# A change to a kernel

A Trainium2 kernel in raw Bass. Each change is traced through the code before it is run; then its result is given, and at the end why.

## The inputs

From the reference program:

~~~python
kernel_name = 'mk_xattn_ffn_d1_seqx_r8_c887e4'
~~~

The reference program's inputs, by name, type and shape:

~~~text
x: float32 [8, 256, 256]
ctx_2048: float32 [8, 1601, 256]
L0_xattn_context_lens: int32 [1]
L0_xattn_Wq: float32 [256, 256]
L0_xattn_bq: float32 [256]
L0_xattn_gq: float32 [256]
L0_xattn_Wk: float32 [256, 256]
L0_xattn_bk: float32 [256]
L0_xattn_gk: float32 [256]
L0_xattn_Wv: float32 [256, 256]
L0_xattn_bv: float32 [256]
L0_xattn_Wk_img: float32 [256, 256]
L0_xattn_bk_img: float32 [256]
L0_xattn_gk_img: float32 [256]
L0_xattn_Wv_img: float32 [256, 256]
L0_xattn_bv_img: float32 [256]
L0_xattn_Wo: float32 [256, 256]
L0_xattn_bo: float32 [256]
L0_ffn_gate_weight: float32 [64, 256]
L0_ffn_inv_mapping: int32 [8, 8]
L0_ffn_mask_up_W: float32 [8, 256, 8]
L0_ffn_gate_W: float32 [8, 176, 256]
L0_ffn_gate_qa: float32 [8, 8, 8, 256]
L0_ffn_gate_qb: float32 [8, 8, 176, 8]
L0_ffn_gate_scale: float32 [8, 176]
L0_ffn_up_W: float32 [8, 176, 256]
L0_ffn_up_qa: float32 [8, 8, 8, 256]
L0_ffn_up_qb: float32 [8, 8, 176, 8]
L0_ffn_up_scale: float32 [8, 176]
L0_ffn_down_W: float32 [8, 256, 176]
L0_ffn_down_qa: float32 [8, 8, 8, 176]
L0_ffn_down_qb: float32 [8, 8, 256, 8]
L0_ffn_down_scale: float32 [8, 256]
L0_ffn_sh_gate_W: float32 [352, 256]
L0_ffn_sh_up_W: float32 [352, 256]
L0_ffn_sh_down_W: float32 [256, 352]
~~~

## The kernel

This version passes the check below. Parts that the changes do not touch are left out, as marked.

~~~python
from contextlib import ExitStack
import numpy as np
import concourse.bass as bass
from concourse import mybir
F32 = mybir.dt.float32
BF16 = mybir.dt.bfloat16
I32 = mybir.dt.int32
ALU = mybir.AluOpType
ACT = mybir.ActivationFunctionType
AX = mybir.AxisListType.X
P = 128
B, SQ, D = 8, 256, 256
HEADS, HD = 16, 16
IMG, CTX = 257, 1601
TXT = CTX - IMG
NT_ALL = -(-CTX // P)
NT_SHORT = 4
SHORT_LEN = NT_SHORT * P - IMG
MIXED = IMG // P
S_ALL = NT_ALL + 1
QT = SQ // P
TOK = B * SQ
NTOK = TOK // P
SPLIT = 6 * HD
EXTRA = P - SPLIT
# ... lines 26 to 28 left out
EXPERTS, SLOTS, RANK, TOPK = 8, 8, 8, 6
INTER, SHARED = 176, 352
I2 = INTER - P
E_ALL = EXPERTS * SLOTS
CH = 512
NCH = TOK // CH
CT = CH // P
EPS_LN, EPS_RMS = 1e-5, 1e-6
MAGIC = 0x5F3759DF
W1C = 4 * P
# ... lines 39 to 46 stand in the diff
    "sg_done", "h_done", "d_full", "dw_done", "y_full", "y_done",
)
class Chain:
    def __init__(self, eng, sem):
        self.eng, self.sem, self.n = eng, sem, 0
    def did(self, ins):
        ins.then_inc(self.sem, 1)
        self.n += 1
        return self.n
    def need(self, n):
        self.eng.wait_ge(self.sem, n)
    def link(self, ins):
        self.need(self.did(ins))
def clear(nc, sems):
    with nc.Block() as block:
        @block.gpsimd
        def _(pool):
            for s in sems:
                pool.sem_clear(s)
def rsqrt(dve, c, y, v, t):
# ... lines 67 to 73 stand in the diff
def spread(ap, at, n):
    ap = ap.unsqueeze(at)
    shape = list(ap.shape)
    shape[at] = n
    return ap.broadcast_to(shape)
def attention(nc, g, NT, tag):
    S = NT + 1
    chunks = [list(range(c, min(c + 4, NT))) for c in range(0, NT, 4)]
    NC = len(chunks)
    kind = [0 if k < MIXED else 1 if k == MIXED else 2 for k in range(NT)]
    W = NT * P
    bank, x1 = g["bank"], g["x1"]
    with ExitStack() as ctx:
        def sb(n, s, d=F32):
            return ctx.enter_context(nc.sbuf_tensor(f"{n}_{tag}", s, d))
        sems = []
        def sem(n):
            sems.append(g["sems"][n])
            return sems[-1]
        PREFETCH = int(NT == NT_SHORT)
        double = lambda n, s, d=F32: [sb(f"{n}_{j}", s, d) for j in range(1 + PREFETCH)]
        KT = double("KT", [P, HEADS, W], BF16)
        QX = double("QX", [P, HEADS, SQ], BF16)
        Vx = double("Vx", [P, S, HEADS, 2 * HD])
        Kst = sb("Kst", [P, 4 * HEADS, SPLIT], BF16)
        Qst = sb("Qst", [P, QT * HEADS, SPLIT], BF16)
        M6 = sb("M6", [P, QT * HEADS, EXTRA], BF16)
        KV = sb("KV", [P, NT, 2 * D])
        xn = sb("xn", [P, QT, D])
# ... lines 103 to 111 stand in the diff
        mx = sb("mx", [P, QT * HEADS, 2])
        mxt = sb("mxt", [P, QT * HEADS, NC])
        PT = sb("PT", [P, 1 + PREFETCH, GRP, 4, SQ])
        PB = PT.shape[1]
        ctxT = (double("ctxT", [P, S, 2, P]) if PREFETCH else
                [PT[:].rearrange("p a i k n -> p (a i k n)")[:, 0:S * 2 * P].rearrange("p (s k n) -> p s k n", s=S, k=2)])
        Osb = sb("Osb", [P, 2 * SQ])
        rden = sb("rden", [P, 4, GRP])
        att = sb("att", [P, QT, D]) if NT == NT_SHORT else xn
        at1 = sb("at1", [P, QT, GRP, HD])
        at2 = sb("at2", [P, QT, GRP, HD])
        attT = sb("attT", [P, 2, SQ]) if NT == NT_SHORT else xnT
# ... lines 124 to 129 stand in the diff
            flag = sctx.enter_context(nc.sbuf_tensor(f"flag_{tag}", [P, 1], F32))
            with nc.Block() as block:
                @block.sync
                def _(sp):
                    sp.dma_start(krow[SPLIT:P, :], g["key_rows"][:, 0:W]).then_inc(loaded, 16)
                    if PREFETCH:
                        sp.dma_start(ctxT[0][:], g["ctxT"][0, :, 0:S * 2 * P].rearrange("p (s k n) -> p s k n", s=S, k=2)
                                     ).then_inc(ctx_once, 16)
                        sp.wait_ge(ctx_once, 16)
# ... lines 139 to 160 stand in the diff
                                                    g["vmask"][:, s:s + 1], None, ALU.add))
                    c.did(dve.scalar_tensor_tensor(kz[:], g["is_txt"][:, 0:NT], flag[:, 0:1],
                                                   g["is_img"][:, 0:NT], ALU.mult, ALU.add))
# ... lines 164 to 178 stand in the diff
        m5_full, m5_free = sem("bank5_full"), sem("bank5_free")
# ... lines 180 to 193 stand in the diff
            if j >= 2:
                eng.wait_ge(free[j % 2], j // 2)
            return bank(6 + j % 2)
        def see(eng, u):
            j = at[u]
            eng.wait_ge(full[j % 2], j // 2 + 1)
            return bank(6 + j % 2)
        def copied(eng, u):
            j = at[u]
            eng.wait_ge(free[j % 2], j // 2 + 1)
        def load_keys(sp, b, par):
            sp.dma_start(ctxT[par][:, :, :, :], g["ctxT"][bass.ds(b, 1), :, 0:S * 2 * P]
                         .rearrange("o p (s k n) -> p (o s) k n", s=S, k=2)).then_inc(ctx_in, 16)
        def parts_of(ci):
            n = QT if ci < 0 else len(chunks[ci])
            st = Qst if ci < 0 else Kst
            src = (q[:] if ci < 0 else KV[:, chunks[ci][0]:chunks[ci][0] + n, 0:D]).rearrange("p t (h d) -> p t h d", d=HD)
            rows = st[:, 0:n * HEADS, :].rearrange("p a (j d) -> p a j d", d=HD)
            return n, src, lambda j: rows[:, :, j, :].rearrange("p (t h) d -> p t h d", h=HEADS)
        def step(front=None, back=None, ahead=None):
            if front:
                fb, fp = front
            if back:
                bb, bp = back
            with nc.Block() as block:
                @block.sync
                def _(sp):
# ... lines 221 to 227 left out
                    if loads:
                        sp.wait_ge(ctx_in, 16 * loads)
                @block.gpsimd
                def _(pool):
                    if not front:
                        return
                    cp = lambda o, i: pool.tensor_scalar(o, i, 1.0, 0.0, ALU.mult, ALU.add)
                    for k in range(NT):
                        copied(pool, ("kv", k))
                        v = KV[:, k, D:2 * D].rearrange("p (h d) -> p h d", d=HD)
                        for s in ([k] if k < MIXED else [k, k + 1] if k == MIXED else [k + 1]):
                            pool.tensor_scalar(Vx[fp][:, s, :, 0:HD], v, g["vmask"][:, s:s + 1], 0.0, ALU.mult, ALU.add)
# ... lines 240 to 248 stand in the diff
                def _(act):
                    def square(i, src):
# ... lines 251 to 272 stand in the diff
                        act.activation(KT[fp][0:SPLIT, 2 * hp:2 * hp + 2, ci * 4 * P:ci * 4 * P + w],
                                       see(act, u).bitcast(BF16)[0:SPLIT, 0:2 * w].rearrange("p (h n) -> p h n", h=2),
                                       ACT.Copy).then_inc(free[at[u] % 2], 1)
                    def exponentials(n):
                        unit, i = n // GRP, n % GRP
                        ci = unit % NC
                        if i == 0 and unit >= PB:
                            act.wait_ge(p_used, unit - PB + 1)
                        act.wait_ge(st_full, n + 1)
                        w = len(chunks[ci]) * SQ
                        act.activation(PT[:, unit % PB, i, 0:len(chunks[ci]), :].rearrange("p k n -> p (k n)"),
                                       g["pair"](n % 2)[:, 0:w], ACT.Exp).then_inc(st_free, 1)
                    def copy_sums(gr):
                        act.wait_ge(p_used, (gr + 1) * NC)
                        if gr:
                            act.wait_ge(m5_full, gr)
                        act.activation(Osb[:], bank(4), ACT.Copy).then_inc(o_copied, 1)
                    def exponential_units(lo, hi):
                        for n in range(lo * NC, hi * NC):
                            exponentials(n)
                            if n % (GRP * NC) == 1 and n > GRP * NC:
                                copy_sums(n // (GRP * NC) - 1)
# ... lines 295 to 310 stand in the diff
                        exponential_units(10, 12)
                    if front:
                        first_parts(0)
                    if back:
                        exponential_units(12, 16)
                        copy_sums(3)
                    if front:
                        for ci in range(NC):
                            if ci:
                                first_parts(ci)
                            for hp in range(HEADS // 2):
                                key_rows(ci, hp)
                        o = see(act, ("mt",)).bitcast(BF16)
                        for i in range(2):
                            act.activation(QX[fp][SPLIT:P, i:HEADS:GRP, :],
                                           o[EXTRA * i:EXTRA * (i + 1), :].rearrange("p (a n) -> p a n", a=GRP), ACT.Copy)
                @block.vector
# ... lines 328 to 354 stand in the diff
                        rsqrt(dve, c, rs[:], ms[:], tmp[:])
                        c.did(dve.tensor_scalar(rs[:, 0:QT], rs[:, 0:QT], float(HD) ** -0.5, None, ALU.mult))
                        c.link(dve.tensor_tensor(rs[:, QT:QT + NT], rs[:, QT:QT + NT], kz[:], ALU.mult))
                        for i in range(QT):
                            ins = dve.scalar_tensor_tensor(q[:, i, :], q[:, i, :], rs[:, i:i + 1], g["gq"][:],
                                                           ALU.mult, ALU.mult)
                        ins.then_inc(qn_done, 1)
                        for k in range(NT):
                            ins = dve.scalar_tensor_tensor(KV[:, k, 0:D], KV[:, k, 0:D], rs[:, QT + k:QT + k + 1],
                                                           g["gk"][:, kind[k], :], ALU.mult, ALU.mult)
                        ins.then_inc(kn_done, 1)
# ... lines 366 to 376 stand in the diff
                        u = ("qt", hq)
                        dve.tensor_copy(QX[fp][0:SPLIT, 4 * hq:4 * hq + 4, :],
# ... lines 379 to 399 stand in the diff
                            dst = M6[:, :, 1 + j:5 + j:3]
                            ins = dve.tensor_copy(dst, mx[:])
                            c.link(ins) if j < 2 else ins.then_inc(m_done, 1)
                            if j < 2:
                                c.link(dve.tensor_tensor(mx[:], mx[:], dst, ALU.subtract))
                        o = see(dve, ("mt",)).bitcast(BF16)
                        for i in range(2, GRP):
                            ins = dve.tensor_copy(QX[fp][SPLIT:P, i:HEADS:GRP, :],
                                                  o[EXTRA * i:EXTRA * (i + 1), :].rearrange("p (a n) -> p a n", a=GRP))
                        ins.then_inc(free[at[("mt",)] % 2], 1)
# ... lines 410 to 423 left out
                        c.did(dve.tensor_tensor(xs, xs, spread(g["bo"][:], 1, QT), ALU.add))
# ... lines 425 to 427 left out
                    def output():
                        xs = x1[:, bass.ds(bb * QT, QT), :]
                        dve.wait_ge(m5_full, 6)
                        dve.tensor_tensor(xs, bank(5).rearrange("p (t n) -> p t n", t=QT), xs, ALU.add).then_inc(m5_free, 1)
# ... lines 432 to 469 left out
                def _(pe):
                    def project_keys(k):
                        o = take(pe, ("kv", k))
                        todo = [(s, w, kk) for s, w in ([(k, 0)] if k < MIXED else [(k, 0), (k + 1, 1)] if k == MIXED else
                                                        [(k + 1, 1)]) for kk in range(2)]
                        for n, (s, w, kk) in enumerate(todo):
                            ins = pe.matmul(o, ctxT[fp][:, s, kk, :], g["wkv"][:, w, kk, :],
                                            start=(n == 0), stop=(n == len(todo) - 1))
                        ins.then_inc(full[at[("kv", k)] % 2], 1)
                    def query_columns():
                        pe.wait_ge(xn_done, 1)
                        o = take(pe, ("xn",))
                        for k in range(2):
                            for i in range(QT):
                                ins = pe.transpose(o[:, k * SQ + i * P:k * SQ + (i + 1) * P], xn[:, i, k * P:(k + 1) * P], idf[:])
                        ins.then_inc(full[at[("xn",)] % 2], 1)
                    def project_queries():
                        o = take(pe, ("q",))
                        copied(pe, ("xn",))
                        for i in range(QT):
                            for k in range(2):
                                ins = pe.matmul(o[:, i * D:(i + 1) * D], xnT[:, k, i * P:(i + 1) * P], g["wq"][:, k, :],
# ... lines 492 to 499 stand in the diff
                        o = take(pe, u).bitcast(BF16)
                        for i in range(4):
                            for kk in range(QT):
                                ins = pe.transpose(o[0:SPLIT, (i * QT + kk) * P:(i * QT + kk + 1) * P],
                                                   Qst[:, kk * HEADS + 4 * hq + i, :], idb[:])
                        ins.then_inc(full[at[u] % 2], 1)
                    def key_rows(ci, hp):
                        n = len(chunks[ci])
                        u = ("kt", ci, hp)
                        o = take(pe, u).bitcast(BF16)
                        for i in range(2):
                            for kk in range(n):
                                ins = pe.transpose(o[0:SPLIT, (i * n + kk) * P:(i * n + kk + 1) * P],
                                                   Kst[:, kk * HEADS + 2 * hp + i, :], idb[:])
# ... lines 514 to 526 stand in the diff
                        for a in range(GRP):
                            for qt in range(QT):
                                ins = pe.transpose(o[:, (a * QT + qt) * P:(a * QT + qt + 1) * P],
                                                   M6[:, qt * HEADS + GRP * a:qt * HEADS + GRP * (a + 1), :]
                                                   .rearrange("p h e -> p (h e)"), idb[:])
                        ins.then_inc(full[at[("mt",)] % 2], 1)
                    def scores(n):
                        unit, i = n // GRP, n % GRP
                        h = unit // NC * GRP + i
                        if n >= 2:
                            pe.wait_ge(st_free, n - 1)
                        for kk, k in enumerate(chunks[unit % NC]):
                            ins = pe.matmul(g["pair"](n % 2)[:, kk * SQ:(kk + 1) * SQ],
# ... lines 540 to 562 left out
                    def score_units(lo, hi):
                        for n in range(lo * NC, hi * NC):
                            scores(n)
                            if n % GRP == 1 and n > GRP:
                                values(n // GRP - 1)
                            if n % (GRP * NC) == 3 and n > GRP * NC:
                                sums_to_tokens(n // (GRP * NC) - 1)
                    def output_rows():
                        pe.wait_ge(att_done, HEADS // GRP)
# ... lines 572 to 577 left out
                    def output():
                        pe.wait_ge(m5_free, 5)
                        for i in range(QT):
                            for k in range(2):
                                ins = pe.matmul(bank(5)[:, i * D:(i + 1) * D], attT[:, k, i * P:(i + 1) * P], g["wo"][:, k, :],
                                                start=(k == 0), stop=(k == 1))
                        ins.then_inc(m5_full, 1)
                    if front:
                        if PREFETCH == 0:
                            pe.wait_ge(ctx_in, 16)
# ... lines 588 to 611 stand in the diff
                        three_parts(-1)
                        for hq in range(2):
                            query_rows(hq)
                    if back:
                        score_units(12, 14)
                    if front:
                        for hq in range(2, HEADS // 4):
                            query_rows(hq)
                    if back:
                        score_units(14, 16)
                        values(HEADS // GRP * NC - 1)
                    for ci in range(NC if front else 0):
# ... lines 624 to 644 left out
        if PREFETCH:
            step(front=(0, 0), ahead=(1, 1))
            clear(nc, sems)
            with nc.Fori(0, B // 2 - 1) as pair:
                b = pair * 2
                step(front=(b + 1, 1), back=(b, 0), ahead=(b + 2, 0))
                clear(nc, sems)
                step(front=(b + 2, 0), back=(b + 1, 1), ahead=(b + 3, 1))
                clear(nc, sems)
            step(front=(B - 1, 1), back=(B - 2, 0))
            clear(nc, sems)
            step(back=(B - 1, 1))
            clear(nc, sems)
        else:
            with nc.Fori(0, B) as b:
                step(front=(b, 0))
                clear(nc, sems)
                step(back=(b, 0))
                clear(nc, sems)
def routing(nc, g, ctx0):
    bank, x1, xT = g["bank"], g["x1"], g["xT"]
    with ExitStack() as ctx:
        def sb(n, s, d=F32):
            return ctx.enter_context(nc.sbuf_tensor(n, s, d))
        sems = []
        def sem(n):
            sems.append(g["sems"][n])
            return sems[-1]
        bn = sb("r_bn", [P, CT, 6])
        mv = sb("r_mv", [P, CT, 2])
# ... lines 675 to 677 left out
        xn = sb("r_xn", [P, CT, D])
# ... lines 679 to 696 left out
        w_in, dvc = sem("r_w_in"), sem("r_dvc")
        with nc.Block() as block:
            @block.sync
            def _(sp):
# ... lines 701 to 703 left out
            def _(dve):
# ... lines 705 to 709 left out
        clear(nc, sems)
        pe_s, ac = sem("r_pe"), sem("r_ac")
        xn_d, xT_d, e_in, wd_d = sem("r_xn"), sem("r_xT"), sem("r_exp_in"), sem("r_wd")
        wdT_d, pk_d, wT_d, out_d = sem("r_wdT"), sem("r_packed"), sem("r_wT"), sem("r_out")
        with nc.Fori(0, NCH) as ch:
            with nc.Block() as block:
                @block.vector
                def _(dve):
                    c = Chain(dve, dvc)
                    xin = lambda i: x1[:, bass.ds(ch * CT + i, 1), :].rearrange("p o d -> p (o d)")
# ... lines 720 to 738 left out
                    dve.tensor_tensor(sc_, lg, m1[:].broadcast_to([P, CT, E_ALL]), ALU.subtract).then_inc(e_in, 1)
# ... lines 740 to 749 left out
                    dve.tensor_tensor(left[:], sc[:], left[:], ALU.subtract).then_inc(wd_d, 1)
# ... lines 751 to 757 left out
                    dve.tensor_tensor(fm[:], fm[:], m8[:].broadcast_to([P, CT * EXPERTS, SLOTS]),
                                      ALU.subtract).then_inc(e_in, 1)
# ... lines 760 to 764 left out
                    dve.tensor_tensor(pk[:].rearrange("p t (e k) -> p t e k", k=SLOTS),
                                      fm[:].rearrange("p (t e) k -> p t e k", t=CT),
                                      s8[:].rearrange("p (t e) o -> p t e o", t=CT).broadcast_to([P, CT, EXPERTS, SLOTS]),
                                      ALU.mult).then_inc(pk_d, 1)
# ... lines 769 to 774 left out
                    dve.tensor_tensor(parts[:, 2, :], left_w[:], parts[:, 1, :], ALU.subtract).then_inc(wT_d, 1)
                @block.scalar
                def _(act):
# ... lines 778 to 784 left out
                def _(pe):
# ... lines 786 to 810 left out
                def _(sp):
                    sp.wait_ge(wT_d, 1)
                    sp.dma_start(g["w_dram"][0:E_ALL, bass.ds(ch * CH, CH)], wTs[:]).then_inc(out_d, 16)
# ... lines 814 to 818 left out
            clear(nc, sems)
def experts(nc, g):
    bank, x1, xT = g["bank"], g["x1"], g["xT"]
    with ExitStack() as ctx:
        def sb(n, s, d=F32):
            return ctx.enter_context(nc.sbuf_tensor(n, s, d))
        sems = []
        def sem(n):
            sems.append(g["sems"][n])
            return sems[-1]
# ... lines 829 to 840 left out
        part = sb("part", [P, W1C], BF16)
# ... lines 842 to 849 left out
        w_in = [sem("w_in_a"), sem("w_in_b")]
        sh_in, dvc = sem("sh_in"), sem("e_dvc")
        wm_full, wm_read, wm_done, q_done = sem("wm_full"), sem("wm_read"), sem("wm_done"), sem("qb_done")
        a_full, aw_done, g_full = sem("a_full"), sem("aw_done"), sem("g_full")
        sg_done, h_done = sem("sg_done"), sem("h_done")
        d_full, dw_done, y_full, y_done = sem("d_full"), sem("dw_done"), sem("y_full"), sem("y_done")
        def load(sp, f, j):
# ... lines 857 to 863 left out
            for s in range(2):
                sp.dma_start(WB[j][s * E_ALL:(s + 1) * E_ALL, :],
                             spread(g["w_dram"][bass.ds(f * SLOTS, SLOTS), :], 1, RANK)).then_inc(w_in[j], 16)
# ... lines 867 to 872 left out
        with nc.Block() as block:
            @block.sync
            def _(sp):
# ... lines 876 to 883 left out
            def _(pool):
# ... lines 885 to 888 left out
            def _(pe):
# ... lines 890 to 915 left out
            def _(act):
# ... lines 917 to 923 left out
            def _(dve):
# ... lines 925 to 931 left out
                for ch in range(NCH):
# ... lines 933 to 936 left out
                    dve.tensor_tensor(xs, xs, g["pair"](3), ALU.add).then_inc(y_done, 1)
        clear(nc, sems)
        with nc.Block() as block:
            @block.sync
            def _(sp):
                load(sp, 0, 0)
                sp.wait_ge(w_in[0], LOADS)
        clear(nc, sems)
# ... lines 945 to 948 left out
        with nc.Fori(0, EXPERTS // 2) as pair:
            with nc.Block() as block:
                @block.sync
                def _(sp):
# ... lines 953 to 959 left out
                def _(pool):
                    for j in range(2):
# ... lines 962 to 964 left out
                        pool.tensor_tensor(QB[j][:], QB[j][:], QS[j][:], ALU.mult).then_inc(q_done, 1)
                        pool.wait_ge(q_done, 2 * j + 1)
                        pool.tensor_tensor(DW[j][64:P, 1, :], DW[j][64:P, 1, :], DS[j][64:P, :], ALU.mult).then_inc(q_done, 1)
                @block.tensor
                def _(pe):
# ... lines 970 to 1039 left out
                def _(act):
# ... lines 1041 to 1047 left out
                def _(dve):
# ... lines 1049 to 1066 left out
                    def hidden(n):
                        dve.wait_ge(sg_done, 2 * n + 1)
                        dve.tensor_tensor(hh[n % 2][:, 0, :], out_bank(n, U), sg[:, 0, :], ALU.mult).then_inc(h_done, 1)
                        dve.wait_ge(sg_done, 2 * n + 2)
                        dve.tensor_tensor(hh[n % 2][0:I2, 1, :], out_bank(n, BOTH)[64:64 + I2, :], sg[64:64 + I2, 1, :],
                                          ALU.mult).then_inc(h_done, 1)
                    def weigh_down(n):
                        dve.wait_ge(d_full, n + 1)
                        dve.tensor_tensor(hh[n % 2][64:P, 1, :], bank(A)[64:P, :],
                                          WB[n // NCH][64:P, n % NCH * CH:(n % NCH + 1) * CH], ALU.mult).then_inc(dw_done, 1)
                    def add(n, half):
# ... lines 1078 to 1107 left out
            clear(nc, sems)
def build(nc, a, out):
    g = dict(a)
    with ExitStack() as ctx:
        def sb(n, s, d=F32):
            return ctx.enter_context(nc.sbuf_tensor(n, s, d))
        psum = ctx.enter_context(nc.psum_tensor("psum", [P, 8, 512], F32))
        g["bank"] = lambda n: psum[:, n, :]
        g["pair"] = lambda n: psum[:, 2 * n:2 * n + 2, :].rearrange("p a n -> p (a n)")
        g["w_dram"] = nc.dram_tensor("w_dram", (E_ALL + SLOTS, TOK), F32).ap()
        g["wp_dram"] = nc.dram_tensor("wp_dram", (EXPERTS + 1, 3, SLOTS, TOK), BF16).ap()
        g["sems"] = {n: ctx.enter_context(nc.semaphore(n)) for n in SEMAPHORES}
# ... lines 1120 to 1126 stand in the diff
            bq, gq, bo = ab("bq", [P, D]), ab("gq", [P, D]), ab("bo", [P, D])
            bkv, gk = ab("bkv", [P, 3, 2 * D]), ab("gk", [P, 3, D])
            vmask, is_img, is_txt = ab("vmask", [P, S_ALL]), ab("is_img", [P, NT_ALL]), ab("is_txt", [P, NT_ALL])
            ln, isfew = ab("ln", [P, 1], I32), ab("isfew", [P, 1], I32)
            lf, lg = ab("lf", [P, 1]), ab("lg", [P, 1])
            pairs = [(idf[:], a["ident"]), (row[:], a["row_no"]), (wq[:], a["wqT"]), (wkv[:], a["wkvT"]), (wo[:], a["woT"]),
# ... lines 1133 to 1145 stand in the diff
                    sp.dma_start(bkv[0:1, 1, :], a["bkv"][0:1]).then_inc(stored, 16)
                    sp.dma_start(gk[0:1, 1, :], a["gk"][0:1]).then_inc(stored, 16)
# ... lines 1148 to 1162 stand in the diff
                attention(nc, g, NT_SHORT, "few")
            with nc.Else():
                attention(nc, g, NT_ALL, "all")
        with ExitStack() as ectx:
            g["xT"] = ectx.enter_context(nc.sbuf_tensor("xT", [P, 2, TOK], F32))
            g["sums"] = ectx.enter_context(nc.sbuf_tensor("sums", [P, NTOK, EXPERTS], F32))
            routing(nc, g, ctx)
            experts(nc, g)
        with nc.Block() as block:
            @block.sync
            def _(sp):
                sp.dma_start(out.rearrange("b (t p) d -> p (b t) d", p=P), g["x1"][:]).then_inc(stored, 16)
                sp.wait_ge(stored, 16)
def lay_out(i):
# ... lines 1177 to 1182 left out
    for k in range(NT_ALL):
        part = c[:, :, k * P:(k + 1) * P]
# ... lines 1185 to 1190 left out
    L = "L0_xattn_"
    o["wqT"], o["woT"] = halves(f(L + "Wq")), halves(f(L + "Wo"))
    wkv = np.stack([np.concatenate([f(L + "Wk_img"), f(L + "Wv_img")], 1), np.concatenate([f(L + "Wk"), f(L + "Wv")], 1)])
# ... lines 1194 to 1222 left out
    for t, (a, _) in enumerate(TERMS):
# ... lines 1224 to 1260 left out
~~~

## The check

Each version is built for the chip and then run in the instruction-level simulator with its race detector on. The run must end, and the outputs must be finite and agree with the reference within bounds. A version can fail by a data race, a semaphore race, a deadlock, NaN or inf, wrong values, a read of memory that it has not written, or a refusal by the build. The simulator fills memory that was never written with NaN and refuses most reads of bytes that still belong to an earlier tile.

## Change 1, to the kernel above

~~~diff
--- before.py
+++ after.py
@@ -39,8 +39,8 @@
 TERMS = ((0, 0), (0, 1), (0, 2), (1, 0), (1, 1), (2, 0))
 SH_T = [(0, P), (P, P), (2 * P, SHARED - 2 * P)]
 SEMAPHORES = (
-    "dvc", "acc", "loaded", "ctx_once", "bank6_full", "bank7_full", "bank6_free", "bank7_free", "ctx_in",
-    "xn_done", "kn_done", "qn_done", "k1_done", "k2_done", "k3_done", "r1_done", "r2_done",
+    "dvc", "acc", "loaded", "ctx_once", "v_zero", "mask_ready", "bank6_full", "bank7_full", "bank6_free", "bank7_free", "ctx_in",
+    "xn_done", "kn_done", "qn_done", "max_full", "max_free", "k1_done", "k2_done", "k3_done", "r1_done", "r2_done",
     "m_done", "bank5_full", "bank5_free", "st_full", "st_free", "p_used", "o_copied", "att_done", "r_w_in",
     "r_dvc", "r_pe", "r_ac", "r_xn", "r_xT", "r_exp_in", "r_wd", "r_wdT", "r_packed", "r_wT", "r_out", "w_in_a",
     "w_in_b", "sh_in", "e_dvc", "wm_full", "wm_read", "wm_done", "qb_done", "a_full", "aw_done", "g_full",
@@ -67,7 +67,7 @@
     vi, yi = v.bitcast(I32), y.bitcast(I32)
     c.link(dve.tensor_scalar(yi, vi, 1, None, ALU.logical_shift_right))
     c.link(dve.tensor_scalar(yi, yi, -1.0, float(MAGIC), ALU.mult, ALU.add))
-    for _ in range(4):
+    for _ in range(3):
         c.link(dve.scalar_tensor_tensor(t, v, -0.5, y, ALU.mult, ALU.mult))
         c.link(dve.tensor_tensor(t, t, y, ALU.mult))
         c.link(dve.scalar_tensor_tensor(y, t, 1.5, y, ALU.add, ALU.mult))
@@ -103,9 +103,7 @@
         xnT = sb("xnT", [P, 2, SQ])
         q = sb("q", [P, QT, D])
         junk = sb("junk", [P, D])
-        bn = sb("bn", [P, QT, 6])
-        mv = sb("mv", [P, QT, 2])
-        vr, rx, tx = [sb(n, [P, QT]) for n in ("vr", "rx", "tx")]
+        ln_b = sb("ln_b", [P, QT, 2])
         ms = sb("ms", [P, QT + NT])
         rs = sb("rs", [P, QT + NT])
         tmp = sb("tmp", [P, QT + NT])
@@ -124,6 +122,7 @@
         kz = sb("kz", [P, NT])
         idf, idb = g["idf"], g["idb"]
         dvc, acc, loaded, ctx_once = sem("dvc"), sem("acc"), sem("loaded"), sem("ctx_once")
+        v_zero, mask_ready = sem("v_zero"), sem("mask_ready")
         with ExitStack() as sctx:
             krow = KV[:].rearrange("p k n -> p (k n)")[:, 0:W]
             lenf = sctx.enter_context(nc.sbuf_tensor(f"lenf_{tag}", [P, 1], F32))
@@ -139,22 +138,29 @@
                 @block.scalar
                 def _(act):
                     act.wait_ge(loaded, 16)
+                    if PREFETCH:
+                        act.wait_ge(mask_ready, 1)
+                        act.activation(KT[1][SPLIT:P, :, :], spread(krow[SPLIT:P, :], 1, HEADS), ACT.Copy)
                 @block.tensor
                 def _(pe):
                     pe.wait_ge(loaded, 16)
                 @block.gpsimd
                 def _(pool):
+                    for t in Vx:
+                        ins = pool.memset(t[:], 0.0)
+                    ins.then_inc(v_zero, 1)
                     pool.wait_ge(loaded, 16)
                 @block.vector
                 def _(dve):
                     c = Chain(dve, dvc)
-                    for t in QX + [M6] + Vx:
+                    for t in QX + [M6]:
                         c.did(dve.memset(t[:], 0.0))
                     c.link(dve.tensor_copy(lenf[:], g["len"][:]))
                     c.link(dve.tensor_scalar(flag[:], lenf[:], 1.0, None, ALU.is_ge))
                     c.did(dve.memset(M6[:, :, 0:1], 1.0))
                     for t in QX:
                         c.did(dve.memset(t[SPLIT:SPLIT + 1, :, :], 1.0))
+                    dve.wait_ge(v_zero, 1)
                     for t in Vx:
                         for s in range(S):
                             c.did(dve.tensor_scalar(t[:, s, :, HD:2 * HD], t[:, s, :, HD:2 * HD],
@@ -164,15 +170,16 @@
                     dve.wait_ge(loaded, 16)
                     m = krow[SPLIT:SPLIT + 1, :]
                     c.link(dve.tensor_scalar(m, m, lenf[SPLIT:SPLIT + 1, 0:1], NEG, ALU.is_ge, ALU.mult))
-                    c.link(dve.tensor_scalar(m, m, flag[SPLIT:SPLIT + 1, 0:1], None, ALU.mult))
-                    for t in KT:
-                        c.link(dve.tensor_copy(t[SPLIT:P, :, :], spread(krow[SPLIT:P, :], 1, HEADS)))
+                    dve.tensor_scalar(m, m, flag[SPLIT:SPLIT + 1, 0:1], None, ALU.mult).then_inc(mask_ready, 1)
+                    dve.wait_ge(mask_ready, 1)
+                    dve.tensor_copy(KT[0][SPLIT:P, :, :], spread(krow[SPLIT:P, :], 1, HEADS))
             clear(nc, sems)
         full = [sem("bank6_full"), sem("bank7_full")]
         free = [sem("bank6_free"), sem("bank7_free")]
         ctx_in = sem("ctx_in")
         xn_done = sem("xn_done")
         kn_done, qn_done = sem("kn_done"), sem("qn_done")
+        max_full, max_free = sem("max_full"), sem("max_free")
         k1_done, k2_done, k3_done = sem("k1_done"), sem("k2_done"), sem("k3_done")
         r1_done, r2_done = sem("r1_done"), sem("r2_done")
         m_done = sem("m_done")
@@ -180,14 +187,8 @@
         st_full, st_free = sem("st_full"), sem("st_free")
         p_used, o_copied = sem("p_used"), sem("o_copied")
         att_done = sem("att_done")
-        uses = [("kv", k) for k in range(NT)] + [("xn",), ("q",)] + [("qt", hq) for hq in range(HEADS // 4)]
-        for ci in range(NC):
-            for hp in range(HEADS // 2 + 1):
-                if hp < HEADS // 2:
-                    uses += [("kt", ci, hp)]
-                if hp:
-                    uses += [("max", h, qt, ci) for h in (2 * hp - 2, 2 * hp - 1) for qt in range(QT)]
-        uses += [("mt",)]
+        uses = [("xn",), ("q",)] + [("kv", k) for k in range(NT)] + [("qt", hq) for hq in range(HEADS // 4)]
+        uses += [("kt", ci, hp) for ci in range(NC) for hp in range(HEADS // 2)] + [("mt",)]
         at = {u: j for j, u in enumerate(uses)}
         def take(eng, u):
             j = at[u]
@@ -240,9 +241,9 @@
                     for ci in range(-1, NC):
                         n, src, part = parts_of(ci)
                         pool.wait_ge(r1_done, ci + 2)
-                        for j in ([1, 4] if ci < 0 else [3, 4]):
-                            ins = cp(part(j), src)
-                        ins.then_inc(k2_done, 1)
+                        cp(part(4), src).then_inc(k2_done, 1)
+                        pool.wait_ge(k2_done, 2 * (ci + 1) + 1)
+                        cp(part(1 if ci < 0 else 3), part(4)).then_inc(k2_done, 1)
                         pool.wait_ge(r2_done, ci + 2)
                         cp(part(2 if ci < 0 else 5), src).then_inc(k3_done, 1)
                 @block.scalar
@@ -251,22 +252,23 @@
                         act.activation(junk[:], src, ACT.Square, accum_out=ms[:, i:i + 1]).then_inc(acc, 1)
                     def squares_of_keys(k):
                         copied(act, ("kv", k))
-                        if k:
-                            act.wait_ge(acc, k)
+                        act.wait_ge(acc, QT + k)
                         square(QT + k, KV[:, k, 0:D])
                     def squares_of_queries():
                         copied(act, ("q",))
                         for i in range(QT):
-                            act.wait_ge(acc, NT + i)
+                            if i:
+                                act.wait_ge(acc, i)
                             square(i, q[:, i, :])
                     def first_parts(ci):
                         n, src, part = parts_of(ci)
                         act.wait_ge(qn_done if ci < 0 else kn_done, 1)
                         if ci > 0:
                             see(act, ("kt", ci - 1, HEADS // 2 - 1))
-                        for j in ([0, 3, 5] if ci < 0 else [0, 1, 2]):
-                            ins = act.activation(part(j), src, ACT.Copy)
-                        ins.then_inc(k1_done, 1)
+                        act.activation(part(0), src, ACT.Copy).then_inc(k1_done, 1)
+                        act.wait_ge(k1_done, 3 * (ci + 1) + 1)
+                        for j in ([3, 5] if ci < 0 else [1, 2]):
+                            act.activation(part(j), part(0), ACT.Copy).then_inc(k1_done, 1)
                     def key_rows(ci, hp):
                         w = len(chunks[ci]) * P
                         u = ("kt", ci, hp)
@@ -295,16 +297,16 @@
                     if back:
                         exponential_units(0, 4)
                     if front:
-                        squares_of_keys(0)
-                        squares_of_keys(1)
+                        squares_of_queries()
                     if back:
                         exponential_units(4, 6)
                     if front:
-                        for k in range(2, NT):
+                        for k in range(NT):
                             squares_of_keys(k)
-                        squares_of_queries()
-                    if back:
-                        exponential_units(6, 10)
+                            if back and k == 1:
+                                exponential_units(6, 8)
+                    if back:
+                        exponential_units(8 if front else 6, 10)
                     if front:
                         first_parts(-1)
                     if back:
@@ -328,27 +330,19 @@
                 def _(dve):
                     c = Chain(dve, dvc)
                     def norm_queries():
-                        xin = lambda i: x1[:, bass.ds(fb * QT + i, 1), :].rearrange("p o d -> p (o d)")
+                        c.link(dve.tensor_copy(ln_b[:], g["x_norm"][:, bass.ds(fb * QT, QT), :]))
                         for i in range(QT):
-                            c.did(dve.bn_stats(bn[:, i, :], xin(i)))
-                        c.need(c.n)
-                        for i in range(QT):
-                            c.did(dve.bn_aggr(mv[:, i, :], bn[:, i, :]))
-                        c.need(c.n)
-                        c.link(dve.tensor_scalar(vr[:], mv[:, :, 1], EPS_LN, None, ALU.add))
-                        rsqrt(dve, c, rx[:], vr[:], tx[:])
-                        for i in range(QT):
-                            ins = dve.tensor_scalar(xn[:, i, :], xin(i), mv[:, i, 0:1], rx[:, i:i + 1],
-                                                    ALU.subtract, ALU.mult)
+                            ins = dve.tensor_scalar(xn[:, i, :], x1[:, bass.ds(fb * QT + i, 1), :].rearrange("p o d -> p (o d)"),
+                                                    ln_b[:, i, 0:1], ln_b[:, i, 1:2], ALU.subtract, ALU.mult)
                         ins.then_inc(xn_done, 1)
                     def biases():
-                        for k in range(NT):
-                            dve.tensor_tensor(KV[:, k, :], see(dve, ("kv", k)), g["bkv"][:, kind[k], :],
-                                              ALU.add).then_inc(free[at[("kv", k)] % 2], 1)
                         dve.tensor_copy(xnT[:].rearrange("p k n -> p (k n)"), see(dve, ("xn",))
                                         ).then_inc(free[at[("xn",)] % 2], 1)
                         dve.tensor_tensor(q[:], see(dve, ("q",)).rearrange("p (t n) -> p t n", t=QT),
                                           spread(g["bq"][:], 1, QT), ALU.add).then_inc(free[at[("q",)] % 2], 1)
+                        for k in range(NT):
+                            dve.tensor_tensor(KV[:, k, :], see(dve, ("kv", k)), g["bkv"][:, kind[k], :],
+                                              ALU.add).then_inc(free[at[("kv", k)] % 2], 1)
                     def rms_norm():
                         dve.wait_ge(acc, QT + NT)
                         c.link(dve.tensor_scalar(ms[:], ms[:], 1.0 / D, EPS_RMS, ALU.mult, ALU.add))
@@ -366,11 +360,11 @@
                     def first_rest(ci):
                         n, src, part = parts_of(ci)
                         dve.wait_ge(qn_done if ci < 0 else kn_done, 1)
-                        dve.wait_ge(k1_done, ci + 2)
+                        dve.wait_ge(k1_done, 3 * (ci + 1) + 1)
                         dve.tensor_tensor(src, src, part(0), ALU.subtract).then_inc(r1_done, 1)
                     def second_rest(ci):
                         n, src, part = parts_of(ci)
-                        dve.wait_ge(k2_done, ci + 2)
+                        dve.wait_ge(k2_done, 2 * (ci + 1) + 1)
                         dve.wait_ge(r1_done, ci + 2)
                         dve.tensor_tensor(src, src, part(4), ALU.subtract).then_inc(r2_done, 1)
                     def query_rows(hq):
@@ -379,21 +373,20 @@
                                         see(dve, u).bitcast(BF16)[0:SPLIT, :].rearrange("p (h n) -> p h n", h=4)
                                         ).then_inc(free[at[u] % 2], 1)
                     def maxima(ci, hp):
+                        w = len(chunks[ci]) * P
                         for h in (2 * hp, 2 * hp + 1):
-                            for qt in range(QT):
-                                s_ = see(dve, ("max", h, qt, ci))
-                                col = qt * HEADS + h
-                                w = len(chunks[ci]) * P
-                                lo = 0
-                                if ci == 0:
-                                    c.did(dve.tensor_reduce(mx[:, col, 0:1], s_[:, 0:IMG], AX, ALU.max))
-                                    lo = IMG
-                                dve.tensor_reduce(mxt[:, col, ci:ci + 1], s_[:, lo:w], AX, ALU.max).then_inc(
-                                    free[at[("max", h, qt, ci)] % 2], 1)
+                            n = ci * HEADS + h
+                            dve.wait_ge(max_full, n + 1)
+                            s_ = g["pair"](n % 2).rearrange("p (t n) -> p t n", t=QT)
+                            lo = 0
+                            if ci == 0:
+                                c.did(dve.tensor_reduce(mx[:, h:QT * HEADS:HEADS, 0:1], s_[:, :, 0:IMG], AX, ALU.max))
+                                lo = IMG
+                            dve.tensor_reduce(mxt[:, h:QT * HEADS:HEADS, ci:ci + 1], s_[:, :, lo:w], AX, ALU.max
+                                              ).then_inc(max_free, 1)
                     def minus_maxima():
                         c.need(c.n)
-                        for u in uses[-3:-1]:
-                            copied(dve, u)
+                        dve.wait_ge(max_free, NC * HEADS)
                         c.link(dve.tensor_reduce(mx[:, :, 1:2], mxt[:], AX, ALU.max))
                         c.link(dve.tensor_scalar(mx[:], mx[:], -1.0, None, ALU.mult))
                         for j in range(3):
@@ -492,8 +485,8 @@
                                                 start=(k == 0), stop=(k == 1))
                         ins.then_inc(full[at[("q",)] % 2], 1)
                     def three_parts(ci):
-                        pe.wait_ge(k1_done, ci + 2)
-                        pe.wait_ge(k2_done, ci + 2)
+                        pe.wait_ge(k1_done, 3 * (ci + 2))
+                        pe.wait_ge(k2_done, 2 * (ci + 2))
                         pe.wait_ge(k3_done, ci + 2)
                     def query_rows(hq):
                         u = ("qt", hq)
@@ -514,13 +507,16 @@
                         ins.then_inc(full[at[u] % 2], 1)
                     def maxima(ci, hp):
                         copied(pe, ("kt", ci, hp))
+                        w = len(chunks[ci]) * P
                         for h in (2 * hp, 2 * hp + 1):
+                            n = ci * HEADS + h
+                            if n >= 2:
+                                pe.wait_ge(max_free, n - 1)
                             for qt in range(QT):
-                                u = ("max", h, qt, ci)
-                                w = len(chunks[ci]) * P
-                                pe.matmul(take(pe, u)[:, 0:w], QX[fp][0:SPLIT + 1, h, qt * P:(qt + 1) * P],
-                                          KT[fp][0:SPLIT + 1, h, ci * 4 * P:ci * 4 * P + w], start=True, stop=True
-                                          ).then_inc(full[at[u] % 2], 1)
+                                ins = pe.matmul(g["pair"](n % 2)[:, qt * 2 * SQ:qt * 2 * SQ + w],
+                                                QX[fp][0:SPLIT + 1, h, qt * P:(qt + 1) * P],
+                                                KT[fp][0:SPLIT + 1, h, ci * 4 * P:ci * 4 * P + w], start=True, stop=True)
+                            ins.then_inc(max_full, 1)
                     def maxima_rows():
                         pe.wait_ge(m_done, 1)
                         o = take(pe, ("mt",)).bitcast(BF16)
@@ -588,24 +584,22 @@
                     if back:
                         score_units(0, 2)
                     if front:
+                        query_columns()
+                    if back:
+                        score_units(2, 4)
+                    if front:
+                        project_queries()
                         project_keys(0)
                     if back:
-                        score_units(2, 3)
+                        score_units(4, 6)
                     if front:
                         project_keys(1)
-                    if back:
-                        score_units(3, 6)
-                    if front:
-                        for k in range(2, NT):
+                        project_keys(2)
+                    if back:
+                        score_units(6, 8)
+                    if front:
+                        for k in range(3, NT):
                             project_keys(k)
-                    if back:
-                        score_units(6, 7)
-                    if front:
-                        query_columns()
-                    if back:
-                        score_units(7, 8)
-                    if front:
-                        project_queries()
                     if back:
                         score_units(8, 12)
                     if front:
@@ -1120,7 +1114,7 @@
         g["x1"] = sb("x1", [P, NTOK, D])
         idf, idb, row = sb("idf", [P, P]), sb("idb", [P, P], BF16), sb("row", [P, 1])
         g.update(idf=idf, idb=idb, row=row)
-        loaded, cast, stored = [ctx.enter_context(nc.semaphore(n)) for n in ("c_loaded", "c_cast", "stored")]
+        loaded, cast, stored, x_in = [ctx.enter_context(nc.semaphore(n)) for n in ("c_loaded", "c_cast", "stored", "x_in")]
         with ExitStack() as actx:
             ab = lambda n, s, d=F32: actx.enter_context(nc.sbuf_tensor(n, s, d))
             wq, wkv, wo = ab("wq", [P, 2, D]), ab("wkv", [P, 2, 2, 2 * D]), ab("wo", [P, 2, D])
@@ -1133,13 +1127,16 @@
                      (bq[:], a["bq"].partition_broadcast(P)), (gq[:], a["gq"].partition_broadcast(P)),
                      (bo[:], a["bo"].partition_broadcast(P)), (vmask[:], a["vmask"]), (is_img[:], a["is_img"]),
                      (is_txt[:], a["is_txt"]), (ln[:], a["lens"].partition_broadcast(P))]
-            pairs.append((g["x1"][:], a["x"].rearrange("b (t p) d -> p (b t) d", p=P)))
             for k, (lo, hi, which) in enumerate(((0, P, 0), (0, P, 1), (0, P, 1))):
                 pairs.append((bkv[:, k, :], a["bkv"][which].partition_broadcast(P)))
                 pairs.append((gk[:, k, :], a["gk"][which].partition_broadcast(P)))
+            x_norm = ab("x_norm", [P, NTOK, 2])
+            bn, vr, tx = ab("bn", [P, NTOK, 6]), ab("vr", [P, NTOK]), ab("tx", [P, NTOK])
+            rx = ab("rx", [P, NTOK])
             with nc.Block() as block:
                 @block.sync
                 def _(sp):
+                    sp.dma_start(g["x1"][:], a["x"].rearrange("b (t p) d -> p (b t) d", p=P)).then_inc(x_in, 16)
                     for dst, src in pairs:
                         sp.dma_start(dst, src).then_inc(loaded, 16)
                     sp.wait_ge(loaded, 16 * len(pairs))
@@ -1148,15 +1145,25 @@
                     sp.wait_ge(stored, 32)
                 @block.vector
                 def _(dve):
+                    c = Chain(dve, cast)
+                    dve.wait_ge(x_in, 16)
+                    for t in range(NTOK):
+                        c.did(dve.bn_stats(bn[:, t, :], g["x1"][:, t, :]))
+                    c.need(c.n)
+                    for t in range(NTOK):
+                        c.did(dve.bn_aggr(x_norm[:, t, :], bn[:, t, :]))
+                    c.need(c.n)
+                    c.link(dve.tensor_scalar(vr[:], x_norm[:, :, 1], EPS_LN, None, ALU.add))
+                    rsqrt(dve, c, rx[:], vr[:], tx[:])
+                    c.did(dve.tensor_copy(x_norm[:, :, 1], rx[:]))
                     dve.wait_ge(loaded, 16 * len(pairs))
-                    c = Chain(dve, cast)
                     c.did(dve.tensor_copy(idb[:], idf[:]))
                     c.link(dve.tensor_copy(lf[:], ln[:]))
                     c.link(dve.tensor_scalar(lg[:], lf[:], 1.0, None, ALU.is_ge))
                     c.link(dve.tensor_scalar(lf[:], lf[:], float(SHORT_LEN), None, ALU.is_le))
                     c.link(dve.tensor_tensor(isfew[:], lf[:], lg[:], ALU.mult))
-            clear(nc, [loaded, cast, stored])
-            g.update(wq=wq, wkv=wkv, wo=wo, bq=bq, gq=gq, bo=bo, bkv=bkv, gk=gk, vmask=vmask, is_img=is_img,
+            clear(nc, [loaded, cast, stored, x_in])
+            g.update(x_norm=x_norm, wq=wq, wkv=wkv, wo=wo, bq=bq, gq=gq, bo=bo, bkv=bkv, gk=gk, vmask=vmask, is_img=is_img,
                      is_txt=is_txt, len=ln)
             few = nc.values_load(isfew[0:1, 0:1], min_val=0, max_val=1)
             with nc.If(few > 0):
~~~

### Trace

1. The hunks in order.
   - SEMAPHORES gains `v_zero`, `mask_ready`, `max_full`, `max_free`.
   - `rsqrt` drops from 4 to 3 Newton steps.
   - Attention buffers: bn, mv, vr, rx, tx go; `ln_b` comes.
   - Setup: GpSimd zeroes Vx; ScalarE fills KT[1] from krow, VectorE fills KT[0].
   - `uses`: xn, q first, then kv, qt, kt, mt; the max uses leave banks 6/7.
   - Pool and ScalarE parts: copies of copies, with k1_done counted by 3 and k2_done by 2.
   - ScalarE squares: queries before keys.
   - VectorE: layer-norm statistics come from `x_norm`; biases reordered; maxima read `pair(n % 2)`, banks 0-3.
   - TensorE: matching waits, maxima and order.
   - build: x1 DMA on `x_in`, statistics for 16 token tiles.

2. rsqrt. Is three steps too few? The magic seed is off by about 3.4%; each step squares the error times 1.5: about 1.8e-3, 5e-6, then below fp32 rounding. Closed by arithmetic.

3. build. `sp.dma_start(g["x1"][:]...).then_inc(x_in, 16)` is met by `dve.wait_ge(x_in, 16)` before bn_stats. The chain on `cast` counts 16 after bn_stats (need 16), 32 after bn_aggr, then links. `c.did(dve.tensor_copy(x_norm[:, :, 1], rx[:]))` follows linked reads, and later links wait past its count. x_norm slot 0 is the mean, slot 1 the inverse deviation, matching `ALU.subtract, ALU.mult`. Could x1 have changed before a front uses its statistics? Visible residual writes go to `bb * QT`; front reads `fb * QT`, a batch not yet updated. `x_in` is cleared with the others, and x_norm lives in actx, which encloses attention.

4. Space, long variant, bytes per partition.
   - Attention: KT 53248, QX 8192, Vx 28672, Kst 12288, Qst 6144, M6 2048, KV 26624, xn/xnT/q 6144, junk 1024, PT 16384 (GRP 4), Osb 2048, at1/at2 1024, small ones about 1100: about 164930.
   - Globals: x1 16384, weights 12288, bq/gq/bo 3072, bkv 6144, gk 3072, identities 768, small about 180, new statistics 704: about 42610.

   The sum is about 207540, against roughly 208 KiB (212992) usable as the Trainium skill's SBUF page gives it. It fits by about 5 KiB.

5. Setup. Vx: the two memsets are in order on GpSimd and the last one increments v_zero. Each core takes its share in order, so the completion of the last covers the first. `dve.wait_ge(v_zero, 1)` precedes the read of the HD:2*HD half. The M6 and QX memsets are still followed by two links before row 96 and column 0 are overwritten with 1.0. For the mask, VectorE increments mask_ready after the last write to row 96 of krow; both readers wait for 1, and ScalarE also waits `loaded`. Shapes: KT[1][96:128] is [32,16,512], as is the spread. KT[1] exists only under PREFETCH, which guards it. The last copies carry no increment, but block end orders them, just as the passing code's final ScalarE QX copy depends on it.

6. Bank 6/7 order, NT=4: xn 0, q 1, kv 2-5, qt 6-9, kt 10-17, mt 18. TensorE takes in that order: query_columns, project_queries, project_keys(0), (1), (2), (3). For q, `copied(pe, ("xn",))` waits free[0]>=1, met by VectorE's xnT copy, now first in biases. kv0 takes at free[0]>=1; kv1 at free[1]>=1 (q copied); kv2 at free[0]>=2. mt waits free[0]>=9, after kt hp 6. Can VectorE and ScalarE increments on one free semaphore swap? Use j is filled only after j-2 is freed, so they are serial.

7. Deadlock in a fused step, NC=1, scores n=0..15. TensorE: n 0-1, xn, n 2-3, q, kv0, n 4-5, kv1, kv2, n 6-7, kv3, n 8-11. ScalarE: exp 0-3, query squares, exp 4-5, key squares 0, 1, exp 6-7, key squares 2, 3, exp 8-9. Score 3 needs st_free>=2, available. Query squares need q biased, which needs only TensorE past n=3. Score 7 needs st_free>=6, from exp 5. Could VectorE's unprinted order put back work before biases? The old kv2 take, before n=6, already required biases to have begun, while the first sums_to_tokens comes at n=7; so old progress excludes that. kv3 lies after n=7, but `sums_to_tokens(0)` relies on ScalarE's copy_sums at n=5. The cycle does not form. With no front, ScalarE runs 6-10 whole, covering all n.

8. acc: squares of queries give 1, 2; key k waits QT+k (2..5) and ends at 6, rms_norm's QT+NT. junk overwrites are ordered by these waits.

9. Parts. For ci=-1: part 0 makes k1=1; ScalarE waits 1, then copies to 3 and 5 from part 0 (k1=3). `first_rest` waits 1 and rewrites src in place; does a ScalarE copy still read src? No, they read part(0). For ci=0 the wait is 4; for ci=3 it is 13 and TensorE waits 15. GpSimd: part 4 makes k2 odd, waits 2(ci+1)+1, then copies part 1 or 3 from part(4), covering the skill's stale-read warning about consecutive Pool instructions. second_rest waits the same value; TensorE waits 2(ci+2). Destinations match the old set.

10. Maxima in banks 0-3, the shared region. n=0 and n=1 have no `max_free` wait: does ScalarE still read scores 14 and 15 there? Before the ci loop TensorE runs `values(HEADS // GRP * NC - 1)`, which consumes PT unit 3, written by exp 12-15. Its lines are left out, but exp signals only `st_free`, so ordering that PT read means st_free 16, which also frees the pair. For n>=2, max_free>=n-1 covers n-2. Each qt starts at 512 columns, one bank, and w<=512. VectorE waits max_full n+1 and increments max_free on its later reduce. The mx output h:32:16 gives columns h and 16+h, as qt*HEADS+h did; output [P,2,1] from [P,2,n] has the form of the existing `mx[:, :, 1:2]` reduce. minus_maxima waits NC*16 (16, or 64 in the long variant), exactly the increments. Banks 4 and 5 are untouched.

11. QX readiness for maxima: kt hp 0 copied implies free[0]>=6, covering qt 0 and 2; kt hp 1's take covers qt 3 and so 1, before maxima for heads 4 and up. Row 96 is still 1.0.

12. Nothing followed reaches a failure. The riskiest new access is TensorE's maxima write into pair 0 beside ScalarE's last exponentials; the closing line is `values(HEADS // GRP * NC - 1)` ahead of the loop. The forecast is a pass, with residual risk in the unprinted VectorE order.

Verdict before the run: it passes the check (chance of passing: 86 in 100).

### Result

The version passed the check.

## Why change 1 passed

A near version deadlocked:

~~~text
DeadlockException: Deadlock detected!
simulate(): machine quiescent with 35 timeline(s) still parked — deadlock:
  core 0 I-3164: parked on SemWait { wait: SyncWait { sync_type: semaphore, id: 124, ant_name: Some("st_full"), wait_mode: sem_ge_imm, wait_value: Some(9), wait_reg: None }, receive_overhead_ns: 8 }
  core 0 I-3199: parked on SemWait { wait: SyncWait { sync_type: semaphore, id: 122, ant_name: Some("bank5_full"), wait_mode: sem_ge_imm, wait_value: Some(2), wait_reg: None }, receive_overhead_ns: 7 }
[cut]
~~~

From that version to this one:

~~~diff
--- before.py
+++ after.py
@@ -307,5 +307,5 @@
                                 exponential_units(6, 8)
                     if back:
-                        exponential_units(8, 10)
+                        exponential_units(8 if front else 6, 10)
                     if front:
                         first_parts(-1)
~~~

The change splits ScalarE's exponentials around the keys: `exponential_units(6, 8)` now runs inside the key loop, guarded by `if back and k == 1`, and that loop runs only under `if front`. The last step, `step(back=(B - 1, 1))`, has no front, so the remainder must cover units 6 and 7 itself. `exponential_units(8 if front else 6, 10)` does that.

The near version had `exponential_units(8, 10)`. With NC = 1 and no front, ScalarE goes from n = 5 to n = 8 and waits `act.wait_ge(st_full, n + 1)`, that is 9. TensorE's `scores(n)` waits `st_free` at n - 1; six exponentials allow scores up to n = 7, so `st_full` should stop at 8. The message shows a wait for `st_full` at 9, which fits. The second line, `bank5_full` at 2, is likely VectorE work behind it: the message names no engine, but only ScalarE's code waits `st_full` at n + 1, and ScalarE reaches `m5_full` at 2 only later, in `copy_sums(2)`.

The rule is from the code: each score needs one exponential, in every combination of front and back. In fused steps the order closes too: score 6 needs `st_free` 5 and score 7 needs 6, both met by exponentials 0 to 5 before kv3.

On a chip. No chip run of this version is shown, and a pass in the simulator leaves that open.

The trace in hindsight. Step 7 decided it: "With no front, ScalarE runs 6-10 whole, covering all n." That is the line the near version lacked. The trace nevertheless named the maxima write as the riskiest access, not this one.

Step 4 takes the value of GRP from a left-out line; the buffers that it sums are printed. Step 10 infers from the omitted body of `values` that exponentials 14 and 15 are finished, and step 7 infers VectorE's order from omitted lines. The pass settles the last two doubts for the simulator only: the bank handover and the order held in the runs the check made.

To carry over. When a change moves part of a counted sequence into a loop that runs only under one condition, count the whole sequence for each combination of the step's flags, including the last step that has no front.
